# A change to a kernel

A Trainium2 kernel in raw Bass. Each change is traced through the code before it is run; then its result is given, and at the end why.

## The inputs

From the reference program:

~~~python
kernel_name = 'mk_adaln_d1_jaxref_r8_0d9c51'
~~~

The reference program's inputs, by name, type and shape:

~~~text
L0_attn_x: float32 [2, 1024, 256]
L0_attn_Wq: float32 [256, 256]
L0_attn_bq: float32 [256]
L0_attn_Wk: float32 [256, 256]
L0_attn_bk: float32 [256]
L0_attn_Wv: float32 [256, 256]
L0_attn_bv: float32 [256]
L0_attn_Wo: float32 [256, 256]
L0_attn_bo: float32 [256]
L0_ffn_gate_w: float32 [32, 256]
L0_ffn_w1: float32 [32, 256, 176]
L0_ffn_w2: float32 [32, 176, 256]
L0_ffn_w3: float32 [32, 256, 176]
L0_ffn_sw1: float32 [256, 352]
L0_ffn_sw2: float32 [352, 256]
L0_ffn_sw3: float32 [256, 352]
L0_c: float32 [2, 256]
L0_wmod: float32 [256, 1536]
~~~

## The kernel

This version passes the check below. Parts that the changes do not touch are left out, as marked.

~~~python
from contextlib import ExitStack
import numpy as np
import concourse.bass as bass
from concourse import mybir
F32 = mybir.dt.float32
BF16 = mybir.dt.bfloat16
U32 = mybir.dt.uint32
ALU = mybir.AluOpType
ACT = mybir.ActivationFunctionType
AX = mybir.AxisListType
P = 128
B, S, D = 2, 1024, 256
T = B * S
NT = T // P
BLK = 512
NB = T // BLK
TPB = BLK // P
H, HD = 16, 16
HG = 4
NG = H // HG
DC = D // P
E, TOPK, CAP, INTER = 32, 6, 256, 176
IB = INTER - P
SI = 2 * INTER
SM = [(0, 128), (128, 128), (256, SI - 256)]
NMOD = 6
NEG = -1.0e30
EPS = 1e-5
MIN_GATE = 0.25
Q_SCALE = float(HD) ** -0.5
VW = HD + 1
QPARTS = (0, 0, 1, 1, 0, 2)
KPARTS = (0, 1, 0, 1, 2, 0)
NPROD = len(QPARTS)
ROW_ALIBI = NPROD * HD
ROW_NMAX = ROW_ALIBI + 3
K_MAX = ROW_NMAX
K_EXP = ROW_NMAX + 2
SLOTS = E * CAP
SPT = SLOTS // P
SPE = CAP // P
RING = 4
COL_B = 2 * P
W13 = COL_B + 64 + IB
S_RING, M_RING, STACKS, VRING = 3, 2, 3, 3
UNITS = [(b, qb, g) for b in range(B) for qb in range(S // BLK) for g in range(NG)]
NU = len(UNITS)
def merge(*lists):
    at = sorted(((i + 1) / len(x), n, i) for n, x in enumerate(lists) for i in range(len(x)))
    return [lists[n][i] for _, n, i in at]
def plan():
    def maxes(u):
        return [("max", u, qt, hl, half) for qt in range(TPB) for hl in range(HG) for half in range(UNITS[u][1] + 1)]
    def exps(u):
        n, out = TPB * (UNITS[u][1] + 1), []
        for kt in range(n + 1):
            if kt < n:
                out += [("qk", u, kt, hl) for hl in range(HG)]
            if kt:
                out.append(("pv", u, kt - 1))
        return out
    def normed(tb):
        return [("ln", tb, pr) for pr in range(2)] + [("resid", tb)]
    def project(tb):
        return [("qkp", tb, s, c) for c in range(DC) for s in range(2)] + [("vp", tb, pr) for pr in range(2)]
    def close_x(tb):
        return [("ctxT", tb, 0), ("ctxT", tb, 1), ("wo", tb, 0), ("wo", tb, 1), ("ln2s", tb), ("ln2", tb)]
    def close_h(tb):
        return [("h2T", tb, 0), ("h2T", tb, 1), ("gate", tb)]
    def close_r(tb):
        return [("route", tb, n) for n in range(5)] + [("rank", tb), ("pos", tb)]
    def shared(tb):
        return [("su", tb, m) for m in range(len(SM))] + [("sd", tb, pr) for pr in range(2)]
    items = [("stat", 0), ("mod",)] + normed(0) + project(0) + [("stk", 0), ("stk", 1)]
    items += [("stat", t) for t in range(1, NB)] + maxes(0) + [("neg", 0), ("nmax", 0)]
    for u in range(NU):
        tb, step = u // NG, u % NG
        extra = [("ctx", u - 1)] if u else []
        if u == 0:
            extra += [("row", b, k) for b in range(B) for k in range(2)] + [("wog",)]
        if step == 0 and tb:
            extra += close_x(tb - 1)
        if step == 1:
            extra += (close_h(tb - 1) if tb else []) + (normed(tb + 1) if tb + 1 < NB else [])
        if step == 2:
            extra += (close_r(tb - 1) if tb else []) + (project(tb + 1) if tb + 1 < NB else [])
        if u + 2 < NU:
            extra.append(("stk", u + 2))
        ex = exps(u)
        if u + 1 < NU:
            cut = (len(ex) * 3) // 4
            items += merge(ex[:cut], maxes(u + 1), extra) + [("neg", u + 1)] + ex[cut:-5] + [("nmax", u + 1)] + ex[-5:]
        else:
            items += merge(ex, extra)
        items.append(("acc", u))
    s0, x, last = shared(0), close_x(NB - 1), NB - 1
    items += [("ctx", NU - 1), ("free",)] + x[:2] + s0[:1] + x[2:4] + s0[1:2] + x[4:] + s0[2:] + close_h(last) + shared(1)
    items += close_r(last) + shared(2) + shared(3)
    return items
def load_expert(sp, e, w1, w3, w2, w13_slot, w2_slot, loaded):
    w13 = w13_slot[:, 0:DC * W13].rearrange("p (c n) -> p c n", c=DC)
    for w, k in ((w1, 0), (w3, 1)):
        src = w[bass.ds(e, 1)].rearrange("e (c p) i -> p (e c) i", p=P)
        sp.dma_start(w13[:, :, P * k:P * (k + 1)], src[:, :, 0:P]).then_inc(loaded, 16)
        sp.dma_start(w13[:, :, COL_B + 64 * k:COL_B + 64 * k + IB], src[:, :, P:INTER]).then_inc(loaded, 16)
    sp.dma_start(w2_slot[:, 0, :], w2[bass.ds(e, 1), 0:P, :].rearrange("e p d -> (e p) d")).then_inc(loaded, 16)
    sp.dma_start(w2_slot[0:IB, 1, :], w2[bass.ds(e, 1), P:INTER, :].rearrange("e p d -> (e p) d")).then_inc(loaded, 16)
LOADS_PER_EXPERT = 6
def adaln_kernel(nc, x, Wq, bq, Wk, bk, Wv, bv, Wo, bo, gate_w, w1, w2, w3, sw1, sw2, sw3, c_in, wmod,
                 alibi, ones_rows, zero_row, masks, ident_in, tri_in, iota_in, tok_in, slot_init, out):
    ITEMS = plan()
    ORD, total = {}, {}
    for it in ITEMS:
        ORD[it] = total.get(it[0], 0)
        total[it[0]] = ORD[it] + 1
    VAR = {it: n for n, it in enumerate(i for i in ITEMS if i[0] in ("stat", "ln2s"))}
    READER = {"ln": "A", "qkp": "A", "vp": "D", "nmax": "A", "ctx": "D", "ctxT": "A", "wo": "D",
              "h2T": "A", "gate": "D", "pos": "D", "row": "D"}
    jobs = []
    for it in ITEMS:
        if it[0] == "mod":
            jobs += [("cT", "D"), ("gwT", "D"), ("modT", "D")]
        if it[0] in READER:
            jobs.append((it, READER[it[0]]))
    JOB = {n: j for j, (n, _) in enumerate(jobs)}
    seen, READ = {"A": 0, "D": 0}, []
    for _, r in jobs:
        seen[r] += 1
        READ.append((r, seen[r]))
    def upto(kind, accepts):
        return max(ORD[it] + 1 for it in ITEMS if it[0] == kind and accepts(it))
    def key_block(u, kt):
        return 2 * UNITS[u][0] + kt // TPB
    def diagonal(u, kt):
        j = kt - TPB * UNITS[u][1]
        return (j * P, True) if j >= 0 else (0, False)
    ctx = ExitStack()
    with ctx:
        def sb(name, shape, dt=F32):
            return ctx.enter_context(nc.sbuf_tensor(name, shape, dt))
        def sem(name):
            return ctx.enter_context(nc.semaphore(name))
        q_parts = [nc.dram_tensor(f"q_parts{i}", [3, D, S], BF16, kind="Internal").ap() for i in range(B)]
        k_parts = [nc.dram_tensor(f"k_parts{i}", [3, D, S], BF16, kind="Internal").ap() for i in range(B)]
        h2_rows = nc.dram_tensor("h2_rows", [T + CAP, D], F32, kind="Internal").ap()
        slot_table = nc.dram_tensor("slot_table", [SLOTS, 2], F32, kind="Internal").ap()
        bank = [ctx.enter_context(nc.psum_tensor(f"bank{i}", [P, 512], F32)) for i in range(8)]
# ... lines 148 to 166 left out
        ga, sb_row, cb1, gb, ga_bo = (sb(n, [P, B, D]) for n in ("ga", "sb_row", "cb1", "gb", "ga_bo"))
# ... lines 168 to 170 left out
        mv, mv2 = sb("mv", [P, NT, 2]), sb("mv2", [P, NT, 2])
        var_e, rstd, rstd2 = sb("var_e", [P, NT]), sb("rstd", [P, NT]), sb("rstd2", [P, NT])
        ctx_tok = sb("ctx_tok", [P, TPB, D])
        ctxT = sb("ctxT", [P, 2, 2 * DC * P])
        h2 = sb("h2", [P, TPB, D])
        h2T = sb("h2T", [P, DC, T])
        lg, sc_exp, score = (sb(n, [P, TPB, E]) for n in ("lg", "sc_exp", "score"))
        nlmax, esum, rsum = (sb(n, [P, TPB]) for n in ("nlmax", "esum", "rsum"))
        top = sb("top", [P, TPB, 8])
        topi = sb("topi", [P, TPB, 8], U32)
        topf = sb("topf", [P, TPB, 8])
        onehot = sb("onehot", [P, TPB, TOPK, E])
        onepos = sb("onepos", [P, TPB, TOPK, E])
        member = sb("member", [P, TPB, E], BF16)
        before = sb("before", [P, NT + 1, E], BF16)
        posk, addr, upper = (sb(n, [P, TPB, TOPK]) for n in ("posk", "addr", "upper"))
        slot_ix = sb("slot_ix", [P, NB, TPB, TOPK], U32)
        payload = sb("payload", [P, NB, TPB, TOPK, 2])
        tab = sb("tab", [P, SPT, 2])
        tab_ix = sb("tab_ix", [P, SPT], U32)
        tab_w = sb("tab_w", [P, B, SPT])
        with ExitStack() as first:
            def sb1(name, shape, dt=F32):
                return first.enter_context(nc.sbuf_tensor(name, shape, dt))
            wq_sb, wk_sb, wv_sb = (sb1(n, [P, DC, D]) for n in ("wq_sb", "wk_sb", "wv_sb"))
            wm = sb1("wm", [P, DC, NMOD * D])
            c_rep = sb1("c_rep", [P, DC * B, P])
            hT = sb1("hT", [P, DC, BLK])
            xhat = sb1("xhat", [P, 2, 2, D])
            v32 = sb1("v32", [P, 2, BLK])
            res = sb1("res", [P, BLK])
            parts = sb1("parts", [P, 2, 3, BLK], BF16)
            q_stack = [sb1(f"q_stack{i}", [P, HG, BLK], BF16) for i in range(STACKS)]
# ... lines 204 to 206 left out
            rmax = sb1("rmax", [P, 2, TPB, HG])
            rmax1 = sb1("rmax1", [P, TPB, HG])
            nm = sb1("nm", [P, TPB, 2, HG], BF16)
            nmT = sb1("nmT", [2 * HG, 2, BLK], BF16)
            ctx_f = sb1("ctx_f", [P, BLK])
            ctx_r = sb1("ctx_r", [P, TPB, HG, 1])
        sw1_sb, sw3_sb = sb("sw1_sb", [P, DC, SI]), sb("sw3_sb", [P, DC, SI])
        sw2_sb = sb("sw2_sb", [P, len(SM), D])
        s_sig = sb("s_sig", [P, 2, BLK])
        s_hid = sb("s_hid", [P, 2, len(SM), BLK])
        y_init = sb("y_init", [P, 2, 2, D])
        w13_sb = [sb(f"w13_sb{i}", [P, DC * W13]) for i in range(RING)]
        w2_sb = [sb(f"w2_sb{i}", [P, 2, D]) for i in range(RING)]
        idx_st = [sb(f"idx_st{i}", [P, SPE], U32) for i in range(RING)]
        idx_add = [sb(f"idx_add{i}", [P, SPE], U32) for i in range(2)]
        wt_st = [sb(f"wt_st{i}", [P, B, SPE]) for i in range(RING)]
        gate_0 = [sb(f"gate_0{i}", [P, SPE, D]) for i in range(2)]
# ... lines 224 to 230 left out
        l_const, l_c, l_wm, l_wqk, l_wvo, l_ones, l_init, l_sw, l_h2, l_scat, l_tab = (
            sem("l_" + n) for n in ("const", "c", "wm", "wqk", "wvo", "ones", "init", "sw", "h2", "scat", "tab"))
        l_parts, l_nm, l_y = ([sem(f"l_{n}{i}") for i in range(2)] for n in ("parts", "nm", "y"))
        l_stack = [sem(f"l_stack{i}") for i in range(STACKS)]
        e_w, e_x = ([sem(f"{n}{i}") for i in range(RING)] for n in ("e_w", "e_x"))
# ... lines 236 to 247 left out
        N_CONST = 12
        block = ctx.enter_context(nc.Block())
        def wait_read(eng, name):
            r, n = READ[JOB[name]]
            eng.wait_ge(job_read[r], n)
        def wait_full(eng, name):
            eng.wait_ge(job_full, JOB[name] + 1)
        @block.sync
        def _(sp):
# ... lines 257 to 281 left out
            for it in ITEMS:
# ... lines 283 to 289 left out
                if kind == "stk":
# ... lines 291 to 293 left out
                    for i in range(2):
                        sp.wait_ge(l_parts[i], 16 * 2 * (u // NG + 1))
                    if u >= STACKS:
                        sp.wait_ge(score_full, upto("qk", lambda i: i[1] == u - STACKS))
                    keys = BLK * (qb + 1)
                    for j in range(NPROD):
# ... lines 300 to 305 left out
                    sp.dma_start(k_stack[u % STACKS][ROW_ALIBI:ROW_NMAX, :, 0:keys],
                                 alibi[:, HG * g:HG * (g + 1), 0:keys]).then_inc(s_, 16)
                if kind == "nmax":
                    u = it[1]
                    wait_read(sp, it)
                    for part in range(2):
                        sp.dma_start(q_stack[u % STACKS][ROW_NMAX + part:ROW_NMAX + part + 1, :, :],
                                     nmT[HG * part:HG * (part + 1), u % 2, :]).then_inc(l_nm[u % 2], 16)
                if kind == "ln2":
                    tb = it[1]
                    sp.wait_ge(h2_set, tb + 1)
                    sp.dma_start(h2_rows[BLK * tb:BLK * (tb + 1), :].rearrange("(t p) d -> p t d", p=P),
                                 h2[:, :, :]).then_inc(l_h2, 16)
                if kind == "free":
                    wait_read(sp, ("ctx", NU - 1))
                    sp.wait_ge(exp_done, total["qk"])
                    sp.wait_ge(wo_scaled, 1)
                    sp.dma_start(sw1_sb[:, :, :], sw1.rearrange("(c p) n -> p c n", p=P)).then_inc(l_sw, 16)
                    sp.dma_start(sw3_sb[:, :, :], sw3.rearrange("(c p) n -> p c n", p=P)).then_inc(l_sw, 16)
                    for m, (r0, rn) in enumerate(SM):
                        sp.dma_start(sw2_sb[0:rn, m, :], sw2[r0:r0 + rn, :]).then_inc(l_sw, 16)
                    for r in range(RING):
                        load_expert(sp, r, w1, w3, w2, w13_sb[r], w2_sb[r], e_w[r])
                if kind == "sd":
                    _, tb, pr = it
                    n, r0 = ORD[it], BLK * tb + 2 * P * pr
                    sp.wait_ge(y_set, n + 1)
                    sp.dma_start(out[r0:r0 + 2 * P, :].rearrange("(t p) d -> p t d", p=P),
                                 y_init[:, n % 2, :, :]).then_inc(l_y[n % 2], 16)
            sp.wait_ge(l_scat, 16 * NT * TOPK)
            sp.dma_start(tab[:, :, :], slot_table.rearrange("(p j) n -> p j n", p=P)).then_inc(l_tab, 16)
# ... lines 337 to 343 left out
            def begin(name):
                j = JOB[name]
                if j >= 2:
                    r, n = READ[j - 2]
                    pe.wait_ge(job_read[r], n)
                return job_bank[j % 2]
# ... lines 350 to 542 left out
            def turn(i, r):
                e = i * RING + r
                pe.wait_ge(e_x[r], 32 * i + 32)
                if not (isinstance(e, int) and e < 2):
                    pe.wait_ge(e_xT, e - 1)
                for c in range(DC):
                    for s in range(SPE):
                        ins = pe.transpose(bank[6 + r % 2][:, (SPE * c + s) * P:(SPE * c + s + 1) * P],
                                           xg[r][:, s, c * P:(c + 1) * P], ident[:, :])
                ins.then_inc(e_turned, 1)
# ... lines 553 to 568 left out
            def down(i, r):
                e = i * RING + r
                pe.wait_ge(e_hid, e + 1)
                if not (isinstance(e, int) and e < 2):
                    pe.wait_ge(e_ob, e - 1)
                for s in range(SPE):
                    o = bank[4 + r % 2][:, D * s:D * (s + 1)]
                    pe.matmul(o, hidA[r % 2][:, s * P:(s + 1) * P], w2_sb[r][:, 0, :], start=True, stop=False)
                    ins = pe.matmul(o, hidB[r % 2][:, s * P:(s + 1) * P], w2_sb[r][0:IB, 1, :], start=False, stop=True)
                ins.then_inc(e_down, 1)
            turn(0, 0)
            def body(i, first=False, last=False):
                for r in range(RING):
                    if not (last and r == RING - 1):
                        turn(i + (r + 1) // RING, (r + 1) % RING)
                    up(i, r)
                    if not (first and r == 0):
                        down(i if r else i - 1, (r - 1) % RING)
# ... lines 587 to 592 left out
        def _(act):
            act.wait_ge(l_c, 16)
            act.activation(c_exp_sb[:, :], c_sb[:, :], ACT.Exp, scale=-1.0).then_inc(c_exped, 1)
            for it in ITEMS:
# ... lines 597 to 627 left out
                elif kind == "qk":
# ... lines 629 to 634 left out
                    act.activation(p_t[:, m % 2, hl, q0:BLK], s_bank[ORD[it] % S_RING][:, q0:BLK],
                                   ACT.Exp).then_inc(exp_done, 1)
                elif kind == "ctxT":
                    _, tb, pr = it
                    wait_full(act, it)
                    if tb:
                        wait_full(act, ("wo", tb - 1, pr))
                    act.activation(ctxT[:, pr, :], job_bank[JOB[it] % 2][:, :], ACT.Copy).then_inc(job_read["A"], 1)
                elif kind == "h2T":
                    _, tb, pr = it
# ... lines 645 to 653 left out
                                             accum_out=esum[:, i:i + 1])
                    ins.then_inc(sexp_set, 1)
                elif kind == "su":
                    _, tb, m = it
                    n, rn = ORD[it], SM[m][1]
                    act.wait_ge(su_full, n + 1)
                    if n >= 2:
                        act.wait_ge(hid_set, n - 1)
                    act.activation(s_sig[0:rn, n % 2, :], bank[2 * (n % 2)][0:rn, :], ACT.Silu).then_inc(sig_set, 1)
            def sigs(i, r):
                e = i * RING + r
                act.wait_ge(e_up, e + 1)
                if not (isinstance(e, int) and e < 2):
                    act.wait_ge(e_hid, e - 1)
                act.activation(sigA[r % 2][:, :], bank[2 * (r % 2)][:, 0:CAP], ACT.Silu)
                act.activation(sigB[r % 2][:, :], bank[2 * (r % 2) + 1][0:IB, 0:CAP], ACT.Silu).then_inc(e_sig, 1)
            def gates(i, r):
                e = i * RING + r
                act.wait_ge(e_staged, e + 1)
                if not (isinstance(e, int) and e < 2):
                    act.wait_ge(e_gate, e - 1)
                for s in range(SPE):
                    ins = act.activation(gate_0[r % 2][:, s, :], gb[:, 0, :], ACT.Copy, scale=wt_st[r][:, 0, s:s + 1])
                ins.then_inc(e_gate0, 1)
            def body(i):
                for r in range(RING):
                    gates(i, r)
                    sigs(i, r)
# ... lines 682 to 685 left out
        def _(dve):
            chain = [0]
            def link(ins):
                chain[0] += 1
                ins.then_inc(dve_chain, 1)
                dve.wait_ge(dve_chain, chain[0])
            def split(it):
                n = ORD[it]
                wait_read(dve, it)
                v, pt = v32[:, n % 2, :], parts[:, n % 2, :, :]
                if n:
                    dve.wait_ge(parts_set, n)
                link(dve.tensor_tensor(res[:, :], v, pt[:, 0, :], ALU.subtract))
                link(dve.tensor_copy(pt[:, 1, :], res[:, :]))
                dve.tensor_tensor(pt[:, 2, :], res[:, :], pt[:, 1, :], ALU.subtract).then_inc(parts_set, 1)
            def gate_of(dst, src):
                link(dve.tensor_scalar(sign2[:, :], src, 0.0, 2.0, ALU.is_ge, ALU.mult))
                link(dve.tensor_scalar(sign[:, :], sign2[:, :], -1.0, None, ALU.add))
                link(dve.tensor_tensor(mag[:, :], src, sign[:, :], ALU.mult))
                return dve.scalar_tensor_tensor(out=dst, in0=mag[:, :], scalar=MIN_GATE, in1=sign[:, :],
                                                op0=ALU.max, op1=ALU.mult)
            def row_stats(tiles, into, n):
                if n:
                    dve.wait_ge(var_set, n)
                for i in range(TPB):
                    ins = dve.bn_stats(stats[:, i, :], x_sb[:, tiles + i, :])
                link(ins)
                for i in range(TPB):
                    ins = dve.bn_aggr(into[:, tiles + i, :], stats[:, i, :])
                ins.then_inc(var_set, 1)
# ... lines 716 to 719 left out
            for it in ITEMS:
# ... lines 721 to 731 left out
                    dve.tensor_copy(cT[:, :, :], jb[:, 0:DC * B].rearrange("p (c b) -> p c b", c=DC)).then_inc(job_read["D"], 1)
# ... lines 733 to 738 left out
                    dve.tensor_scalar(ca1[:, :, :], jb[:, 1], 1.0, None, ALU.add).then_inc(job_read["D"], 1)
# ... lines 740 to 780 left out
                elif kind == "neg":
# ... lines 782 to 790 left out
                    dve.scalar_tensor_tensor(out=nm[:, :, 1, :], in0=m, scalar=-1.0, in1=nm[:, :, 0, :],
                                             op0=ALU.mult, op1=ALU.subtract).then_inc(nm_set, 1)
                elif kind == "acc":
                    u = it[1]
                    dve.wait_ge(pv_done, upto("pv", lambda i: i[1] == u))
                    if u:
                        wait_full(dve, ("ctx", u - 1))
                    dve.tensor_copy(ctx_f[:, :], pv_bank[:, :]).then_inc(ctxf_set, 1)
                elif kind == "ctx":
# ... lines 800 to 802 left out
                    if g == 0 and u:
                        wait_full(dve, ("ctxT", u // NG - 1, 1))
                    jb = job_bank[JOB[it] % 2][:, :].rearrange("p (t h d) -> p t h d", t=TPB, h=HG)
                    link(dve.reciprocal(ctx_r[:, :, :, :], jb[:, :, :, HD:HD + 1]))
                    dve.tensor_tensor(ctx_tok[:, :, HG * HD * g:HG * HD * (g + 1)].rearrange("p t (h d) -> p t h d", h=HG),
                                      jb[:, :, :, 0:HD], ctx_r[:, :, :, :].to_broadcast([P, TPB, HG, HD]),
                                      ALU.mult).then_inc(job_read["D"], 1)
                elif kind == "wo":
                    _, tb, pr = it
# ... lines 812 to 814 left out
                    dve.tensor_tensor(xs, job_bank[JOB[it] % 2][:, :].rearrange("p (t d) -> p t d", t=2), xs,
                                      ALU.add).then_inc(job_read["D"], 1)
                elif kind == "ln2s":
                    wait_read(dve, ("wo", it[1], 1))
                    row_stats(TPB * it[1], mv2, VAR[it])
                elif kind == "ln2":
                    tb = it[1]
                    dve.wait_ge(rstd_set, VAR[("ln2s", tb)] + 1)
                    if tb:
                        dve.wait_ge(l_h2, 16 * tb)
                        wait_full(dve, ("h2T", tb - 1, 1))
                    for i in range(TPB):
                        t = TPB * tb + i
                        ins = dve.tensor_scalar(h2[:, i, :], x_sb[:, t, :], mv2[:, t, 0:1], rstd2[:, t:t + 1],
                                                ALU.subtract, ALU.mult)
                    ins.then_inc(x2hat_set, 1)
                elif kind == "gate":
                    wait_full(dve, it)
                    jb = job_bank[JOB[it] % 2][:, 0:TPB * E].rearrange("p (t e) -> p t e", t=TPB)
                    dve.tensor_copy(lg[:, :, :], jb).then_inc(job_read["D"], 1)
                    wait_read(dve, it)
                    dve.tensor_reduce(nlmax[:, :], lg[:, :, :], AX.X, ALU.max, negate=True).then_inc(nlmax_set, 1)
                elif kind == "route":
                    _, tb, n = it
# ... lines 839 to 861 left out
                    else:
                        if tb:
                            wait_full(dve, ("pos", tb - 1))
                        with nc.allow_low_precision(reason="counts up to one are exact"):
                            ins = dve.tensor_reduce(member[:, :, :], onehot[:, :, :, :].rearrange("p t k e -> p t e k"),
# ... lines 867 to 908 left out
            def keep_xT(i, r):
                e = i * RING + r
                dve.wait_ge(e_turned, e + 1)
                if not (isinstance(e, int) and e < 2):
                    dve.wait_ge(e_up, e - 1)
                dve.tensor_copy(xgT[r % 2][:, :, :], bank[6 + r % 2][:, :].rearrange("p (c t) -> p c t", c=DC))\
                   .then_inc(e_xT, 1)
            def hids(i, r):
                e = i * RING + r
                dve.wait_ge(e_sig, e + 1)
                if not (isinstance(e, int) and e < 2):
                    dve.wait_ge(e_down, e - 1)
                dve.tensor_tensor(hidA[r % 2][:, :], sigA[r % 2][:, :], bank[2 * (r % 2)][:, CAP:2 * CAP], ALU.mult)
                dve.tensor_tensor(hidB[r % 2][:, :], sigB[r % 2][:, :], bank[2 * (r % 2) + 1][64:64 + IB, 0:CAP],
                                  ALU.mult).then_inc(e_hid, 1)
            def gates(i, r):
                e = i * RING + r
                dve.wait_ge(e_gate0, e + 1)
                if not (isinstance(e, int) and e < 2):
                    dve.wait_ge(e_ob, e - 1)
                for s in range(SPE):
                    ins = dve.scalar_tensor_tensor(out=gate_w_sb[r % 2][:, s, :], in0=gb[:, 1, :], scalar=wt_st[r][:, 1, s:s + 1],
                                                   in1=gate_0[r % 2][:, s, :], op0=ALU.mult, op1=ALU.add)
                ins.then_inc(e_gate, 1)
            def weigh(i, r):
                e = i * RING + r
                dve.wait_ge(e_down, e + 1)
                dve.wait_ge(e_gate, e + 1)
                if not (isinstance(e, int) and e < 2):
                    dve.wait_ge(e_added, 16 * SPE * (e - 1))
                dve.tensor_tensor(ob[r % 2][:, :, :], bank[4 + r % 2][:, :].rearrange("p (s d) -> p s d", s=SPE),
                                  gate_w_sb[r % 2][:, :, :], ALU.mult).then_inc(e_ob, 1)
            keep_xT(0, 0)
            def body(i, first=False, last=False):
                for r in range(RING):
                    if not (last and r == RING - 1):
                        keep_xT(i + (r + 1) // RING, (r + 1) % RING)
                    gates(i, r)
                    hids(i, r)
                    if not (first and r == 0):
                        weigh(i if r else i - 1, (r - 1) % RING)
# ... lines 950 to 955 left out
        def _(pool):
            chain = [0]
            def link(ins):
                chain[0] += 1
                ins.then_inc(pool_chain, 1)
                pool.wait_ge(pool_chain, chain[0])
            link(pool.memset(neg_half[:, :], -0.5))
            pool.memset(before[:, 0, :], 0.0)
# ... lines 964 to 966 left out
            for it in ITEMS:
                kind = it[0]
                if kind in ("stat", "ln2s"):
                    into, mvx = (rstd, mv) if kind == "stat" else (rstd2, mv2)
                    t = slice(TPB * it[1], TPB * (it[1] + 1))
                    pool.wait_ge(var_set, VAR[it] + 1)
                    link(pool.tensor_scalar(var_e[:, t], mvx[:, t, 1], 1.0, EPS, ALU.mult, ALU.add))
                    pool.tensor_tensor(into[:, t], var_e[:, t], neg_half[:, :], ALU.pow).then_inc(rstd_set, 1)
                elif kind == "ln2":
                    tb = it[1]
                    pool.wait_ge(x2hat_set, tb + 1)
                    h2b = lambda v: v[:, tb // 2:tb // 2 + 1, :].to_broadcast([P, TPB, D])
                    link(pool.tensor_tensor(h2[:, :, :], h2[:, :, :], h2b(cb1), ALU.mult))
                    pool.tensor_tensor(h2[:, :, :], h2[:, :, :], h2b(sb_row), ALU.add).then_inc(h2_set, 1)
                elif kind == "wog":
                    wait_read(pool, ("row", B - 1, 1))
                    pool.wait_ge(l_wvo, 32)
                    for b in range(B):
                        for c in range(DC):
                            pool.tensor_tensor(wo_g[:, b, c, :], wo_sb[:, c, :], ga[:, b, :], ALU.mult)
                        ins = pool.tensor_tensor(ga_bo[:, b, :], bo_row[:, :], ga[:, b, :], ALU.mult)
                    ins.then_inc(wo_scaled, 1)
                    pool.wait_ge(wo_scaled, 1)
                    pool.wait_ge(xhat_set, 2)
                    for i in range(TPB):
# ... lines 992 to 1009 left out
                elif kind == "pos":
# ... lines 1011 to 1022 left out
                    pool.tensor_copy(payload[:, tb, :, :, 0],
                                     tok_id[:, TPB * tb:TPB * (tb + 1)].rearrange("p (t a) -> p t a", a=1)
                                     .to_broadcast([P, TPB, TOPK])).then_inc(slots_set, 1)
                    pool.wait_ge(slots_set, tb + 1)
                    pool.wait_ge(l_init, 48)
                    for i in range(TPB):
                        for k in range(TOPK):
                            pool.indirect_dma_start(
                                slot_table, bass.IndirectOffsetOnAxis(ap=slot_ix[:, tb, i, k:k + 1], axis=0),
                                payload[:, tb, i, k, :], None, bounds_check=SLOTS - 1, oob_is_err=False).then_inc(l_scat, 16)
                elif kind == "su" and ORD[it] == 0:
                    pool.wait_ge(l_sw, 16 * (2 + len(SM)))
                    for r in range(RING):
                        ins = pool.memset(w13_sb[r][:, 0:DC * W13].rearrange("p (c n) -> p c n", c=DC)[:, :, COL_B + IB:COL_B + 64], 0.0)
                    ins.then_inc(pads_set, 1)
            pool.wait_ge(tabix_set, 1)
            pool.wait_ge(l_h2, 16 * NB)
            for i in range(2):
                pool.wait_ge(l_y[i], 16 * total["sd"] // 2)
            def stage(i, r):
                e = i * RING + r
# ... lines 1044 to 1051 left out
                for s in range(SPE):
                    pool.indirect_dma_start(xg[r][:, s, :], None, h2_rows,
                                            bass.IndirectOffsetOnAxis(ap=idx_st[r][:, s:s + 1], axis=0)).then_inc(e_x[r], 16)
            def add(i, r):
                e = i * RING + r
                pool.wait_ge(e_ob, e + 1)
                if not (isinstance(e, int) and e < 1):
                    pool.wait_ge(e_added, 16 * SPE * e)
                pool.sem_inc(pool_at, 1)
                pool.tensor_copy(idx_add[r % 2][:, :], tab_ix[:, bass.ds(SPE * e, SPE)]).then_inc(add_ix, 1)
                pool.wait_ge(add_ix, e + 1)
                pool.sem_inc(pool_at, 1)
                for s in range(SPE):
                    pool.indirect_dma_start(out, bass.IndirectOffsetOnAxis(ap=idx_add[r % 2][:, s:s + 1], axis=0),
                                            ob[r % 2][:, s, :], None, compute_op=ALU.add).then_inc(e_added, 16)
            AHEAD = 3
            for r in range(AHEAD):
                stage(0, r)
            def body(i, first=False, last=False):
                for r in range(RING):
                    if not (last and r >= RING - AHEAD):
                        stage(i + (r + AHEAD) // RING, (r + AHEAD) % RING)
                    if not (first and r == 0):
                        add(i if r else i - 1, (r - 1) % RING)
# ... lines 1076 to 1080 left out
def constants():
# ... lines 1082 to 1085 left out
    for _ in range(3):
# ... lines 1087 to 1093 left out
    return {
        "alibi": np.stack(alibi), "ones_rows": np.ones((3, HG, S), bf), "zero_row": np.zeros((1, D), np.float32),
        "masks": masks, "ident": np.eye(P, dtype=np.float32)[None], "tri": tri,
        "iota": np.tile(np.arange(E, dtype=np.float32), (P, 1)),
# ... lines 1098 to 1100 left out
_INS = ["L0_attn_x", "L0_attn_Wq", "L0_attn_bq", "L0_attn_Wk", "L0_attn_bk", "L0_attn_Wv", "L0_attn_bv", "L0_attn_Wo",
        "L0_attn_bo", "L0_ffn_gate_w", "L0_ffn_w1", "L0_ffn_w2", "L0_ffn_w3", "L0_ffn_sw1", "L0_ffn_sw2", "L0_ffn_sw3",
        "L0_c", "L0_wmod"]
def kernel(**inputs):
# ... lines 1105 to 1112 left out
    for name, a in {**data, **constants()}.items():
        a = _np.ascontiguousarray(a)
        arrays[f"in_{name}"] = a
        args.append(nc.dram_tensor(f"in_{name}", a.shape, _mybir.dt.from_np(a.dtype), kind="ExternalInput").ap())
    args.append(nc.dram_tensor("out_0", (T + CAP, D), _mybir.dt.float32, kind="ExternalOutput").ap())
# ... lines 1118 to 1121 left out
~~~

## The check

Each version is built for the chip and then run in the instruction-level simulator with its race detector on. The run must end, and the outputs must be finite and agree with the reference within bounds. A version can fail by a data race, a semaphore race, a deadlock, NaN or inf, wrong values, a read of memory that it has not written, or a refusal by the build. The simulator fills memory that was never written with NaN and refuses most reads of bytes that still belong to an earlier tile.

## Change 1, to the kernel above

~~~diff
--- before.py
+++ after.py
@@ -45,12 +45,93 @@
 S_RING, M_RING, STACKS, VRING = 3, 2, 3, 3
 UNITS = [(b, qb, g) for b in range(B) for qb in range(S // BLK) for g in range(NG)]
 NU = len(UNITS)
-def merge(*lists):
-    at = sorted(((i + 1) / len(x), n, i) for n, x in enumerate(lists) for i in range(len(x)))
-    return [lists[n][i] for _, n, i in at]
+class Clocks:
+    def __init__(self):
+        self.free = dict.fromkeys(("PE", "ACT", "DVE", "POOL", "SP"), 0.0)
+        self.at = {}
+        self.ring = {}
+    def steps(self, it):
+        kind = it[0]
+        if kind in ("max", "qk", "pv"):
+            w = self.width(it)
+            if kind == "max":
+                return [("PE", 0.03 + 0.42e-3 * w, 0.2), ("DVE", 0.1 + 1.05e-3 * w, 0.1)]
+            if kind == "qk":
+                return [("PE", 0.03 + 0.42e-3 * w, 0.2), ("ACT", 0.08 + 0.82e-3 * w, 0.2)]
+            return [("PE", 1.9e-3 * w, 0.2)]
+        return {
+            "neg": [("DVE", 0.6, 0.2)], "nmax": [("PE", 0.25, 0.2), ("ACT", 0.5, 0.2), ("SP", 1.2, 2.5)],
+            "acc": [("DVE", 0.65, 0.2)], "ctx": [("PE", 0.25, 0.2), ("DVE", 0.7, 0.2)],
+            "stk": [("SP", 6.5, 2.5)],
+            "stat": [("DVE", 1.7, 0.2), ("POOL", 0.5, 0.2)], "ln2s": [("DVE", 1.7, 0.2), ("POOL", 0.5, 0.2)],
+            "ln": [("DVE", 0.7, 0.2), ("PE", 0.25, 0.2), ("ACT", 0.9, 0.2)], "resid": [("POOL", 2.3, 0.2)],
+            "qkp": [("PE", 1.75, 0.2), ("ACT", 1.0, 0.2), ("DVE", 1.9, 0.2), ("SP", 0.6, 2.2)],
+            "vp": [("PE", 1.75, 0.2), ("DVE", 0.7, 0.2)], "row": [("PE", 1.75, 0.2), ("DVE", 1.6, 0.2)],
+            "wog": [("POOL", 3.5, 0.2)], "ctxT": [("PE", 0.25, 0.2), ("ACT", 0.5, 0.2)],
+            "wo": [("PE", 1.75, 0.2), ("DVE", 0.7, 0.2)],
+            "ln2": [("DVE", 1.4, 0.2), ("POOL", 4.5, 0.2)], "h2T": [("PE", 0.25, 0.2), ("ACT", 0.5, 0.2)],
+            "gate": [("PE", 0.7, 0.2), ("DVE", 0.5, 0.2)], "route": [("DVE", 1.2, 0.3)],
+            "rank": [("POOL", 1.0, 0.2)], "pos": [("PE", 0.4, 0.2), ("DVE", 1.8, 0.2), ("POOL", 26.0, 2.0)],
+            "su": [("PE", 3.5, 0.2), ("ACT", 0.6, 0.2), ("DVE", 0.6, 0.2)],
+            "sd": [("PE", 2.6, 0.2), ("DVE", 1.2, 0.2)], "free": [("SP", 12.0, 2.5)], "sw": [("SP", 3.0, 2.5)],
+        }[kind]
+    @staticmethod
+    def width(it):
+        u = it[1]
+        if it[0] == "max":
+            return (it[2] + 1) * P if it[4] == UNITS[u][1] else BLK
+        return BLK - max(0, it[2] - TPB * UNITS[u][1]) * P
+    def needs(self, it):
+        kind, u = it[0], it[1] if len(it) > 1 else 0
+        tb = u
+        if kind == "max":
+            return [("stk", u)]
+        if kind == "qk":
+            return [("nmax", u)]
+        if kind == "pv":
+            return [("qk", u, it[2], HG - 1)]
+        if kind == "neg":
+            return [("max", u, TPB - 1, HG - 1, UNITS[u][1])]
+        if kind == "acc":
+            return [("pv", u, TPB * (UNITS[u][1] + 1) - 1)]
+        return {"nmax": [("neg", u)], "ctx": [("acc", u)], "stk": [("qkp", u // NG, 1, DC - 1), ("qk", u - STACKS, TPB * (UNITS[u - STACKS][1] + 1) - 1, HG - 1)],
+                "ln": [("stat", tb)], "qkp": [("ln", tb, 1)], "vp": [("ln", tb, 1)],
+                "ctxT": [("ctx", NG * tb + NG - 1)], "wo": [("ctxT",) + it[1:]], "ln2s": [("wo", tb, 1)],
+                "ln2": [("ln2s", tb)], "h2T": [("ln2", tb)], "gate": [("h2T", tb, 1)],
+                "route": [("gate", tb)] if len(it) > 2 and it[2] == 0 else [("route", tb, it[2] - 1)] if kind == "route" else [],
+                "rank": [("route", tb, 4)], "pos": [("rank", tb)], "su": [("h2T", tb, 1)],
+                "sd": [("su", tb, len(SM) - 1)]}.get(kind, [])
+    RINGS = {"max": "M", "qk": "S", "pv": "P", "su": "U", "sd": "V"}
+    DEPTH = {"M": M_RING, "S": S_RING, "job": 2, "U": 2, "V": 2}
+    def run(self, it, commit):
+        free = self.free if commit else dict(self.free)
+        ready = max([self.at.get(n, 0.0) for n in self.needs(it)] + [0.0])
+        kind = it[0]
+        ring = self.RINGS.get(kind)
+        if kind in ("nmax", "ctx", "ln", "qkp", "vp", "row", "ctxT", "wo", "h2T", "gate", "pos"):
+            ring = "job"
+        uses = self.ring.setdefault(ring, []) if ring in self.DEPTH else None
+        stall, lost = 0.0, 0.0
+        for n, (engine, cost, latency) in enumerate(self.steps(it)):
+            if engine == "PE" and uses is not None and len(uses) >= self.DEPTH[ring]:
+                ready = max(ready, uses[-self.DEPTH[ring]])
+            now = max(free["PE"], free[engine]) if engine in ("ACT", "DVE") else free[engine]
+            if engine in ("PE", "ACT", "DVE"):
+                lost = max(0.0, ready - now)
+                stall = max(stall, lost if engine == "PE" or n == 0 else lost - 1.0)
+            start = max(free[engine], ready)
+            free[engine] = start + cost
+            ready = start + cost + latency
+            if n < 2 or kind == "ln":
+                bank_read = ready
+        if commit:
+            self.at[it] = ready
+            if uses is not None:
+                uses.append(bank_read)
+        return stall
 def plan():
     def maxes(u):
-        return [("max", u, qt, hl, half) for qt in range(TPB) for hl in range(HG) for half in range(UNITS[u][1] + 1)]
+        return [("max", u, qt, hl, half) for qt in range(TPB) for hl in range(HG) for half in range(UNITS[u][1] + 1)] + [("neg", u), ("nmax", u)]
     def exps(u):
         n, out = TPB * (UNITS[u][1] + 1), []
         for kt in range(n + 1):
@@ -58,7 +139,7 @@
                 out += [("qk", u, kt, hl) for hl in range(HG)]
             if kt:
                 out.append(("pv", u, kt - 1))
-        return out
+        return out + [("acc", u)]
     def normed(tb):
         return [("ln", tb, pr) for pr in range(2)] + [("resid", tb)]
     def project(tb):
@@ -71,32 +152,80 @@
         return [("route", tb, n) for n in range(5)] + [("rank", tb), ("pos", tb)]
     def shared(tb):
         return [("su", tb, m) for m in range(len(SM))] + [("sd", tb, pr) for pr in range(2)]
-    items = [("stat", 0), ("mod",)] + normed(0) + project(0) + [("stk", 0), ("stk", 1)]
-    items += [("stat", t) for t in range(1, NB)] + maxes(0) + [("neg", 0), ("nmax", 0)]
-    for u in range(NU):
+    clocks, items = Clocks(), []
+    def straight(part):
+        for it in part:
+            if it[0] != "mod":
+                clocks.run(it, True)
+        items.extend(part)
+    straight([("stat", 0), ("mod",)] + normed(0) + project(0) + [("stk", 0), ("stk", 1)])
+    extras = [(0, it) for it in [("stk", 2), ("stat", 1)] + normed(1)[:-1] + project(1)
+              + [("row", b, k) for b in range(B) for k in range(2)] + [("wog",), ("sw",), normed(1)[-1], ("stat", 2), ("stat", 3)]]
+    for u in range(1, NU):
         tb, step = u // NG, u % NG
-        extra = [("ctx", u - 1)] if u else []
-        if u == 0:
-            extra += [("row", b, k) for b in range(B) for k in range(2)] + [("wog",)]
-        if step == 0 and tb:
-            extra += close_x(tb - 1)
-        if step == 1:
-            extra += (close_h(tb - 1) if tb else []) + (normed(tb + 1) if tb + 1 < NB else [])
-        if step == 2:
-            extra += (close_r(tb - 1) if tb else []) + (project(tb + 1) if tb + 1 < NB else [])
+        extra = [("ctx", u - 1)]
         if u + 2 < NU:
             extra.append(("stk", u + 2))
-        ex = exps(u)
-        if u + 1 < NU:
-            cut = (len(ex) * 3) // 4
-            items += merge(ex[:cut], maxes(u + 1), extra) + [("neg", u + 1)] + ex[cut:-5] + [("nmax", u + 1)] + ex[-5:]
-        else:
-            items += merge(ex, extra)
-        items.append(("acc", u))
-    s0, x, last = shared(0), close_x(NB - 1), NB - 1
-    items += [("ctx", NU - 1), ("free",)] + x[:2] + s0[:1] + x[2:4] + s0[1:2] + x[4:] + s0[2:] + close_h(last) + shared(1)
-    items += close_r(last) + shared(2) + shared(3)
+        if step == 0:
+            extra += close_x(tb - 1)
+        if step == 0 and tb + 1 < NB:
+            extra += normed(tb + 1)
+        if step == 1 and tb:
+            extra += (project(tb + 1) if tb + 1 < NB else []) + close_h(tb - 1)
+        if step == 2 and tb:
+            extra += close_r(tb - 1)
+        extras += [(u, it) for it in extra]
+    unit_of = dict((it, u) for u, it in extras)
+    at_exp = [0]
+    placed = set(items)
+    def release(n, it, clocks):
+        if n == 0:
+            if it[0] == "max" and ("stk", it[1]) not in placed:
+                return False
+            return True
+        if n == 1:
+            if it[0] == "qk" and ("nmax", it[1]) not in placed:
+                return False
+            if it[0] == "acc" and it[1] and ("ctx", it[1] - 1) not in placed:
+                return False
+            return True
+        return at_exp[0] >= unit_of[it] and all(x in placed for x in clocks.needs(it) if x[0] == "acc")
+    streams = [[x for u in range(NU) for x in maxes(u)], [x for u in range(NU) for x in exps(u)], [it for _, it in extras]]
+    since = 0.0
+    while any(streams):
+        best = None
+        for n, s in enumerate(streams):
+            if not s or not release(n, s[0], clocks):
+                continue
+            rank = n
+            if n == 2 and clocks.free["PE"] - since > EXTRA_GAP:
+                rank = -1
+            key = (round(max(0.0, clocks.run(s[0], False)), 1), rank, n)
+            if best is None or key < best:
+                best = key
+        assert best is not None, [s[:1] for s in streams]
+        it = streams[best[2]].pop(0)
+        clocks.run(it, True)
+        if best[2] == 2:
+            since = clocks.free["PE"]
+        if it[0] == "qk":
+            at_exp[0] = it[1]
+        items.append(it)
+        placed.add(it)
+    last = NB - 1
+    straight([("ctx", NU - 1), ("free",)])
+    chain = close_x(last) + close_h(last) + close_r(last)
+    others = [x for tb in range(NB) for x in shared(tb)]
+    while chain or others:
+        s = chain if chain and (not others or clocks.run(chain[0], False) < CHAIN_FIRST) else others
+        if s is others and others[0][0] in ("su", "sd") and others[0][1] == last and chain:
+            s = chain
+        it = s.pop(0)
+        clocks.run(it, True)
+        items.append(it)
     return items
+EXTRA_GAP = 0.8
+CHAIN_FIRST = 1.0
 def load_expert(sp, e, w1, w3, w2, w13_slot, w2_slot, loaded):
     w13 = w13_slot[:, 0:DC * W13].rearrange("p (c n) -> p c n", c=DC)
     for w, k in ((w1, 0), (w3, 1)):
@@ -174,7 +303,6 @@
         ctxT = sb("ctxT", [P, 2, 2 * DC * P])
         h2 = sb("h2", [P, TPB, D])
         h2T = sb("h2T", [P, DC, T])
-        lg, sc_exp, score = (sb(n, [P, TPB, E]) for n in ("lg", "sc_exp", "score"))
         nlmax, esum, rsum = (sb(n, [P, TPB]) for n in ("nlmax", "esum", "rsum"))
         top = sb("top", [P, TPB, 8])
         topi = sb("topi", [P, TPB, 8], U32)
@@ -189,12 +317,17 @@
         tab = sb("tab", [P, SPT, 2])
         tab_ix = sb("tab_ix", [P, SPT], U32)
         tab_w = sb("tab_w", [P, B, SPT])
+        with ExitStack() as early:
+            wm = early.enter_context(nc.sbuf_tensor("wm", [P, DC, NMOD * D], F32))
+            c_rep = early.enter_context(nc.sbuf_tensor("c_rep", [P, DC * B, P], F32))
+        sw1_sb, sw3_sb = sb("sw1_sb", [P, DC, SI]), sb("sw3_sb", [P, DC, SI])
+        sw2_sb = sb("sw2_sb", [P, len(SM), D])
+        y_init = sb("y_init", [P, 2, 2, D])
+        lg, sc_exp, score = (sb(n, [P, TPB, E]) for n in ("lg", "sc_exp", "score"))
         with ExitStack() as first:
             def sb1(name, shape, dt=F32):
                 return first.enter_context(nc.sbuf_tensor(name, shape, dt))
             wq_sb, wk_sb, wv_sb = (sb1(n, [P, DC, D]) for n in ("wq_sb", "wk_sb", "wv_sb"))
-            wm = sb1("wm", [P, DC, NMOD * D])
-            c_rep = sb1("c_rep", [P, DC * B, P])
             hT = sb1("hT", [P, DC, BLK])
             xhat = sb1("xhat", [P, 2, 2, D])
             v32 = sb1("v32", [P, 2, BLK])
@@ -210,11 +343,8 @@
             nmT = sb1("nmT", [2 * HG, 2, BLK], BF16)
             ctx_f = sb1("ctx_f", [P, BLK])
             ctx_r = sb1("ctx_r", [P, TPB, HG, 1])
-        sw1_sb, sw3_sb = sb("sw1_sb", [P, DC, SI]), sb("sw3_sb", [P, DC, SI])
-        sw2_sb = sb("sw2_sb", [P, len(SM), D])
         s_sig = sb("s_sig", [P, 2, BLK])
         s_hid = sb("s_hid", [P, 2, len(SM), BLK])
-        y_init = sb("y_init", [P, 2, 2, D])
         w13_sb = [sb(f"w13_sb{i}", [P, DC * W13]) for i in range(RING)]
         w2_sb = [sb(f"w2_sb{i}", [P, 2, D]) for i in range(RING)]
         idx_st = [sb(f"idx_st{i}", [P, SPE], U32) for i in range(RING)]
@@ -319,13 +449,14 @@
                 if kind == "free":
                     wait_read(sp, ("ctx", NU - 1))
                     sp.wait_ge(exp_done, total["qk"])
-                    sp.wait_ge(wo_scaled, 1)
+                    for r in range(RING):
+                        load_expert(sp, r, w1, w3, w2, w13_sb[r], w2_sb[r], e_w[r])
+                if kind == "sw":
+                    wait_read(sp, ("row", B - 1, 1))
                     sp.dma_start(sw1_sb[:, :, :], sw1.rearrange("(c p) n -> p c n", p=P)).then_inc(l_sw, 16)
                     sp.dma_start(sw3_sb[:, :, :], sw3.rearrange("(c p) n -> p c n", p=P)).then_inc(l_sw, 16)
                     for m, (r0, rn) in enumerate(SM):
                         sp.dma_start(sw2_sb[0:rn, m, :], sw2[r0:r0 + rn, :]).then_inc(l_sw, 16)
-                    for r in range(RING):
-                        load_expert(sp, r, w1, w3, w2, w13_sb[r], w2_sb[r], e_w[r])
                 if kind == "sd":
                     _, tb, pr = it
                     n, r0 = ORD[it], BLK * tb + 2 * P * pr
@@ -657,6 +788,8 @@
                     _, tb, m = it
                     n, rn = ORD[it], SM[m][1]
                     act.wait_ge(su_full, n + 1)
+                    if n == 0:
+                        wait_read(act, ("ctx", NU - 1))
                     if n >= 2:
                         act.wait_ge(hid_set, n - 1)
                     act.activation(s_sig[0:rn, n % 2, :], bank[2 * (n % 2)][0:rn, :], ACT.Silu).then_inc(sig_set, 1)
@@ -828,6 +961,11 @@
                         ins = dve.tensor_scalar(h2[:, i, :], x_sb[:, t, :], mv2[:, t, 0:1], rstd2[:, t:t + 1],
                                                 ALU.subtract, ALU.mult)
                     ins.then_inc(x2hat_set, 1)
+                    if tb == NB - 1:
+                        h2b = lambda v: v[:, tb // 2:tb // 2 + 1, :].to_broadcast([P, TPB, D])
+                        dve.wait_ge(x2hat_set, tb + 1)
+                        link(dve.tensor_tensor(h2[:, :, :], h2[:, :, :], h2b(cb1), ALU.mult))
+                        dve.tensor_tensor(h2[:, :, :], h2[:, :, :], h2b(sb_row), ALU.add).then_inc(h2_set, 1)
                 elif kind == "gate":
                     wait_full(dve, it)
                     jb = job_bank[JOB[it] % 2][:, 0:TPB * E].rearrange("p (t e) -> p t e", t=TPB)
@@ -972,7 +1110,7 @@
                     pool.wait_ge(var_set, VAR[it] + 1)
                     link(pool.tensor_scalar(var_e[:, t], mvx[:, t, 1], 1.0, EPS, ALU.mult, ALU.add))
                     pool.tensor_tensor(into[:, t], var_e[:, t], neg_half[:, :], ALU.pow).then_inc(rstd_set, 1)
-                elif kind == "ln2":
+                elif kind == "ln2" and it[1] < NB - 1:
                     tb = it[1]
                     pool.wait_ge(x2hat_set, tb + 1)
                     h2b = lambda v: v[:, tb // 2:tb // 2 + 1, :].to_broadcast([P, TPB, D])
@@ -1031,7 +1169,8 @@
                                 slot_table, bass.IndirectOffsetOnAxis(ap=slot_ix[:, tb, i, k:k + 1], axis=0),
                                 payload[:, tb, i, k, :], None, bounds_check=SLOTS - 1, oob_is_err=False).then_inc(l_scat, 16)
                 elif kind == "su" and ORD[it] == 0:
-                    pool.wait_ge(l_sw, 16 * (2 + len(SM)))
+                    wait_read(pool, ("ctx", NU - 1))
+                    pool.wait_ge(exp_done, total["qk"])
                     for r in range(RING):
                         ins = pool.memset(w13_sb[r][:, 0:DC * W13].rearrange("p (c n) -> p c n", c=DC)[:, :, COL_B + IB:COL_B + 64], 0.0)
                     ins.then_inc(pads_set, 1)
~~~

### Trace

1. The hunks in order.
 - `plan()` loses `merge` and gains a `Clocks` model. `neg`/`nmax` join the max stream and `acc` joins the exp stream. Extras become one ordered stream with `release`, a new item `sw` appears, and the tail is mixed from `chain` and `others`.
 - SBUF: `wm` and `c_rep` move to an `early` stack that closes. `sw1_sb`, `sw3_sb`, `sw2_sb`, `y_init`, `lg`, `sc_exp`, `score` follow it, and `first` comes after them.
 - SP: `free` now does only the expert loads and loses `wo_scaled`. `sw` loads the shared weights.
 - ACT: `su` 0 waits for the last `ctx` read.
 - DVE: does the last block's `ln2` scale and shift, incrementing `h2_set`. Pool skips that block.
 - Pool: the pad memset waits on `ctx` and `exp_done` instead of `l_sw`.

2. Python of the planner. `needs` builds its whole dictionary for every kind that its early returns do not catch. `UNITS[u - STACKS]` with u = 0 is index -3, legal; the absent `("qk", -3, ..)` reads 0.0 through `at.get`. The `route` entry indexes `it[2] - 1` only for `route`. `mod` has no entry in `steps`, and `straight` skips it. `EXTRA_GAP` is defined before `plan` is called. `row`, `wog`, `sw`, `free` fall to `[]`. Each item gets one place.

3. Can the stream loop stop with nothing released? `max u` needs `stk u`, an extra of unit u-2 released once `at_exp` reaches u-2. `qk u` needs `nmax u`. `acc u` needs `ctx u-1`, an extra of unit u that needs `acc u-1`, already placed. For u = 15, `stk 15` is in unit 13 and `ctx 14` in unit 15. The assertion does not fire.

4. Does an item wait on a later one? All engines walk the same `ITEMS`, so what matters is that every dependency points backward.
 - `stk u` waits for all `qk` of u-3. `stk(3)` is in unit 1, whose first `qk` follows every `qk` of unit 0. `stk(15)` in unit 13 needs unit 12, complete.
 - `stk(4)` (unit 2) needs `project(1)`, now unit 0. `stk(8)` (unit 6) needs `project(2)`, unit 5. `stk(12)` (unit 10) needs `project(3)`, unit 9.
 - `ln(2)` in unit 4 follows `project(1)`, so the single `hT` is free. `stat 1` precedes `ln(1)`.
 - `ctx(4)` waits for `ctxT(0,1)` full; `close_x(0)` is in unit 4 and `ctx(4)` in unit 5.
 - `resid(1)` sits after `wog`, so `ga_bo` exists. `wog` waits `xhat_set` at 2, which `ln(0)` supplied.
 No forward wait appears in the printed lines.

5. `stk(3)` waits `l_parts[i] >= 32` while DMAs of `project(1)` may be counting toward 64. Can another increment meet that wait? `stk(0)` on the same queue already saw 32 before any `project(1)` DMA was issued, so the value is past 32 for good. The DRAM ranges also differ: `project(1)` fills positions 512 to 1023 of batch 0, while `stk(3)` has qb 0 and reads keys below 512.

6. Maxes may run further ahead; which ring breaks? `stk(u+2)` is released only after the first `qk` of u, so for u at least 1 `nmax(u+2)` follows that `qk`. Unit 0 is the exception: `stk(2)` may be placed early. `nmax(2)` would still need all of maxes 1 and 2 ahead of `qk(0)`. A max costs DVE about 0.23 to 0.64 against 0.08 to 0.25 on PE, so with two M banks the PE stalls and `qk` wins. `nmT` has slots u%2. The two nmax rows of `q_stack[u % 3]` were last read by `qk(u-3)`, covered by the `score_full` wait in `stk(u)`.
 `nm` is single, but `neg(u+1)` still follows `nmax(u)`. Whether `neg` carries its full-wait is in left-out lines; that order held before too. `neg(0)` directly followed by `max(1)` on DVE also matches the old sequence, since maxes(1) came first at 1/16.

7. Layout in bytes per partition. `wm` 2·1536·4 = 12288, `c_rep` 4·128·4 = 2048, sum 14336. The later set: `sw1_sb` and `sw3_sb` 2·2816 = 5632, `sw2_sb` 3072, `y_init` 4096, three score buffers 1536, sum 14336. `first` therefore begins exactly where `c_rep` ends and no live `wm` byte is shared with `wq_sb`. The peak is at most the old one, since both regions shrink by what moved.

8. Who touches `wm` and `c_rep` last? The `mod` and `row` matmuls. `sw` does `wait_read(sp, ("row", B - 1, 1))`; the DVE read follows the PE fill, so the 8704 bytes are free. `y_init` crosses into `c_rep`'s start, but DVE writes it only in the tail. `lg` is first written at `gate(0)` in unit 5 behind `wait_full`, a later PE job than every `row`. `sc_exp` follows through `nlmax_set`.

9. `s_sig` (bytes 0 to 4095 of `first`) now covers `wq_sb` and `wk_sb`. `s_hid` (4096 to 16383) covers `wv_sb`, `hT`, `xhat` and part of `v32`. ACT has the new wait on the last `ctx`. DVE writes `s_hid` after performing that read itself.

10. `free` without `wo_scaled`: expert loads cover `first` buffers. `ctx 15` read lies after PE's `wo` items of blocks 0 to 2, which consume `wo_g`, the output of `wog`. `exp_done` at its total covers ACT's writes. The pad memset takes the same two waits and writes columns 304 to 319; the loads write 256 to 303 and 320 to 367, disjoint.

11. DVE `ln2(3)`: `dve.wait_ge(x2hat_set, tb + 1)` closes the read after the tensor_scalar loop, and `link` closes the multiply before the add. The Trainium skill says a same-engine read-after-write on VectorE needs such a semaphore. `h2_set` now has two incrementers: can DVE's be mistaken for Pool's third? DVE first waits `l_h2` at 48, whose third DMA followed `h2_set >= 3`. Pool adds 1 to 3, DVE the fourth. Pool's `ln2` branch skips tb 3 and no printed later branch catches it.

12. Tail. Shared blocks 0 to 2 have their `h2T` from units 5, 9 and 13. Block 3 is held back while `chain` is non-empty, so it follows `h2T(3)`. PSUM: `su` uses banks 0 to 3 and may now directly follow `free`. The last `pv` needed the last exps, and `nmax 15` needed every max read, both before PE's `ctx 15`; the S and M readers are done. `pv_bank` was copied before that transpose. Jobs use their own pair, as the former mixed tail did.

13. Weighing. The riskiest new access is the `sw` DMA into the bytes of `wm` during attention, closed by the wait on `("row", B - 1, 1)`. Next is the shared `h2_set`, closed by the `l_h2` wait. The byte sums match exactly and every traced dependency points backward. Remaining risk sits in left-out waits of `neg`, `ln`, `resid` and PE's `su`. The forecast is a pass.

Verdict before the run: it passes the check (chance of passing: 80 in 100).

### Result

The version passed the check.

## Why change 1 passed

A near version deadlocked:

~~~text
DeadlockException: Deadlock detected!
simulate(): machine quiescent with 17 timeline(s) still parked — deadlock:
  core 0 I-146: parked on SemWait { wait: SyncWait { sync_type: semaphore, id: 149, ant_name: Some("parts_set"), wait_mode: sem_ge_imm, wait_value: Some(9), wait_reg: None }, receive_overhead_ns: 0 }
  core 0 I-4401: parked on SemWait { wait: SyncWait { sync_type: semaphore, id: 138, ant_name: Some("job_full"), wait_mode: sem_ge_imm, wait_value: Some(28), wait_reg: None }, receive_overhead_ns: 4 }
[cut]
~~~

From that version to this one (the hunks that bear on the fault; 12 others are left out):

~~~diff
--- before.py
+++ after.py
@@ -160,6 +160,6 @@
         items.extend(part)
     straight([("stat", 0), ("mod",)] + normed(0) + project(0) + [("stk", 0), ("stk", 1)])
-    extras = [(0, it) for it in [("stat", t) for t in range(1, NB)]
-              + [("row", b, k) for b in range(B) for k in range(2)] + [("wog",), ("stk", 2)]]
+    extras = [(0, it) for it in [("stk", 2), ("stat", 1)] + normed(1)[:-1] + project(1)
+              + [("row", b, k) for b in range(B) for k in range(2)] + [("wog",), ("sw",), normed(1)[-1], ("stat", 2), ("stat", 3)]]
     for u in range(1, NU):
         tb, step = u // NG, u % NG
@@ -171,10 +171,9 @@
         if step == 0 and tb + 1 < NB:
             extra += normed(tb + 1)
-        if step == 1:
-            extra += (project(tb + 1) if tb + 1 < NB else []) + close_h(tb - 1)[:3 if tb else 0]
+        if step == 1 and tb:
+            extra += (project(tb + 1) if tb + 1 < NB else []) + close_h(tb - 1)
         if step == 2 and tb:
             extra += close_r(tb - 1)
         extras += [(u, it) for it in extra]
-    extras[len([e for e in extras if e[0] == 0]):0] = [(0, it) for it in normed(1)] + [(0, it) for it in project(1)]
     unit_of = dict((it, u) for u, it in extras)
     at_exp = [0]
~~~

The place most likely to break is the uniqueness of items. `ORD[it]` and `JOB` are keyed by the item, so a second copy overwrites the first copy's number.

The near version inserted `project(1)` into unit 0's extras by slice assignment. At u = 1 (step 1, tb = 0) its `if step == 1:` added `project(1)` again. `qkp` of block 0 has ordinals 0 to 3, block 1's first copy takes 4 to 7, and the second copy overwrites those with 8 to 11. At the first copy, DVE's `split` begins with `wait_read(dve, it)`, which already asks for the read of the second copy's job. Behind it, `if n: dve.wait_ge(parts_set, n)` would ask for 8, while only 4 increments can have come.

The message's `parts_set` wait of 9 is not that wait for 8; it fits ordinal 8 plus one, likely a consumer's wait in left-out lines before it stores the parts. `job_full` 28 fits job 27: 11 setup jobs, 4 `row`, 2 `ln`, 6 first-copy projections, three `nmax` and one `ctx` come to 27 before it, if the planner placed three `nmax` there. Which engine each parked instruction belongs to is likely, not printed.

Here `if step == 1 and tb:` skips u = 1, so `project(1)` appears once, in unit 0; blocks 2 and 3 come once each, in units 5 and 9. The deciding rule comes from the code: one number per item, so each item once.

On a chip. No chip run of this version is shown, and a pass in the simulator leaves that open.

The trace in hindsight. The forecast was right. The near version's fault turns on step 2's "Each item gets one place", which is true here but was stated without a count, and no later step tested it. Step 4 put `project(1)` in unit 0 and blocks 2 and 3 in units 5 and 9, yet did not ask whether unit 1 adds it again. The byte sums in steps 7 to 9 recount correctly (14336 against 14336; `s_hid` at 4096 to 16383). Step 6's argument that `nmax(2)` would not precede `qk(0)` is a guess from the cost model, and its `neg` wait is in left-out lines, as are waits behind steps 4 and 12. The simulator pass settles those doubts for the checker only.

To carry over. When a schedule builder moves items between lists and ordinals are stored in a dictionary keyed by the item, count every item's occurrences, including the small loop indices where the old branch still adds it.
